# A change to a kernel

A Trainium2 kernel in raw Bass. Each change is traced through the code before it is run; then its result is given, and at the end why.

## The inputs

From the reference program:

~~~python
kernel_name = 'mk_adj_preln_d2_adj_512_d3a94c'
~~~

The reference program's inputs, by name, type and shape:

~~~text
x: float32 [128, 128, 512]
adj: bool [128, 128, 128]
L0_gnn_map_w: float32 [512, 512]
L0_gnn_map_b: float32 [512]
L0_gnn_q_w: float32 [512, 512]
L0_gnn_q_b: float32 [512]
L0_gnn_k_w: float32 [512, 512]
L0_gnn_k_b: float32 [512]
L0_gnn_gcn_map_w: float32 [512, 512]
L0_gnn_gcn_map_b: float32 [512]
L0_gnn_gcn_W: float32 [64, 64]
L1_gnn_Wq: float32 [512, 256]
L1_gnn_Wk: float32 [512, 256]
L1_gnn_Wv: float32 [512, 256]
L1_gnn_Wo: float32 [256, 512]
L1_gnn_bo: float32 [512]
~~~

## The kernel

This version passes the check below. Parts that the changes do not touch are left out, as marked.

~~~python
from contextlib import ExitStack
import numpy as np
import concourse.bass as bass
from concourse import mybir
from concourse.alu_op_type import AluOpType as ALU
ACT = mybir.ActivationFunctionType
AX_X = mybir.AxisListType.X
F32 = mybir.dt.float32
F32R = mybir.dt.float32r
BF16 = mybir.dt.bfloat16
F16 = mybir.dt.float16
I32 = mybir.dt.int32
U8 = mybir.dt.uint8
P = 128
B, D = 128, 512
KT = D // P
QUAD = 4
GROUPS = B // QUAD
DH = 64
H0, H1 = 8, 4
PAIRS0, PAIRS1 = H0 // 2, H1 // 2
INNER = H1 * DH
HB = 4
RING = 20
VW = DH + 2
F16_SCALE = 2.0 ** 14
H_NORM2 = float(D)
EXPONENT_BITS = 0x7F800000
THRESHOLD = 0.1
SCALE = DH ** -0.5
# ... lines 31 to 39 left out
LN_OPS = 5 + 4 * NEWTON
SCALE_STEPS = 6
NORM_OPS = 3 + 4 * NEWTON
BASE = 2
def count(n):
    return BASE + n
# ... lines 46 to 68 left out
    first = count(LN_OPS * (first_graph // 2))
# ... lines 70 to 91 left out
def power_of_two(nc, dve, chain, first, bound2, y, scale, inverse, exponent, least=1e-30):
# ... lines 93 to 96 left out
    nc.vector.tensor_scalar(y, y, F16_SCALE, None, ALU.mult).then_inc(chain, 1)
    dve.wait_ge(chain, first + 3)
    nc.vector.tensor_tensor(scale.bitcast(I32), y.bitcast(I32), exponent, ALU.bitwise_and).then_inc(chain, 1)
    dve.wait_ge(chain, first + 4)
    nc.vector.reciprocal(inverse, scale).then_inc(chain, 1)
    dve.wait_ge(chain, first + 5)
def column_norms(nc, out, ones, squares, kts):
    for kt in range(kts):
        last = nc.tensor.matmul(out, ones, squares[:, kt], start=(kt == 0), stop=(kt == kts - 1))
    return last
def small_constants(nc, consts, sem):
    for n, value in enumerate((-0.5, 1.5, LN_EPS, -1.0)):
        ins = nc.gpsimd.memset(consts[:, n], value)
    ins.then_inc(sem, 1)
def split_products(pe, out, lhs_hi, lhs_lo, rhs_hi, rhs_lo, kts):
    last = None
    n = 0
    for kt in range(kts):
        for a, b in ((lhs_hi, rhs_hi), (lhs_hi, rhs_lo), (lhs_lo, rhs_hi)):
# ... lines 116 to 126 stand in the diff
            return ctx.enter_context(nc.sbuf_tensor(name, shape, dt))
        def bank(name):
            return ctx.enter_context(nc.psum_tensor(name, [P, 512], F32))
        def sem(name):
            return ctx.enter_context(nc.semaphore(name))
        w_hi = {k: sb(f"w{k}_hi", [P, KT, D], F16) for k in "qkmv"}
        w_lo = {k: sb(f"w{k}_lo", [P, KT, D], F16) for k in "qkmv"}
        space = sb("space", [P, 2 * QUAD * 2 * D], F16)[:]
        stage = {k: space[:, n * 2 * KT * D:(n + 1) * 2 * KT * D].bitcast(F32).rearrange("p (k n) -> p k n", k=KT)
# ... lines 136 to 142 stand in the diff
        kb = sb("kb", [P, KT])
        bcols = sb("bcols", [P, 4, KT])
        qk = next_layer["room"]
        q_sb = qk[:, 0:2 * KT * D].rearrange("p (g b n) -> p g b n", g=2, b=KT)
        k_sb = qk[:, 2 * KT * D:4 * KT * D].rearrange("p (g b n) -> p g b n", g=2, b=KT)
        raw = [qk[:, n * KT * D:(n + 1) * KT * D].rearrange("p (k n) -> p k n", k=KT) for n in range(5)]
        raw_mapT, raw_map, raw_q, raw_k, raw_g = raw
        gw_bd = qk[:, 5 * KT * D:5 * KT * D + P]
        gb_rows = qk[:, 5 * KT * D + P:5 * KT * D + P + KT * P].rearrange("p (k n) -> p k n", k=KT)
        stage["m"] = raw_mapT
        h16 = sb("h16", [P, 2, 2 * D], F16)
        n16 = sb("n16", [P, 2, 2 * D], F16)
        xg = next_layer["xg"]
# ... lines 156 to 162 stand in the diff
        ones_col = sb("ones_col", [P, 1])
        nT = space.rearrange("p (g j k n) -> p g j k n", g=2, j=QUAD, k=2 * KT)
        v32 = sb("v32", [P, 2, D])
        v_hi = sb("v_hi", [P, 2, QUAD, H0 * VW], F16)
# ... lines 167 to 174 stand in the diff
        mask = sb("mask", [P, 2, QUAD, P], BF16)
        bound = sb("bound", [P, 2, QUAD])
        negmax = sb("negmax", [P, 2, HB])
        zsum = sb("zsum", [P, 4, HB])
        probs = sb("probs", [P, HB, P])
        cprobs = sb("cprobs", [P, HB, P])
        c16 = sb("c16", [P, 2, 2, HB, P], F16)
        cpT = sb("cpT", [P, 4, 2 * HB, P], F16)
# ... lines 183 to 204 stand in the diff
        cpT_loaded = [sem(f"cpT_loaded{n}") for n in range(2)]
        pj_ready, s_ready, av_ready = pe_sems = [sem(n) for n in ("pj_ready", "s_ready", "av_ready")]
        relu_done, hhi_done, q_done, k_done, sq_done, nhi_done, exp_done, cph_done, vhi_done = act_sems = [
            sem(n) for n in ("relu_done", "hhi_done", "q_done", "k_done", "sq_done", "nhi_done", "exp_done", "cph_done",
                             "vhi_done")]
        bn_done, sum_done, n_done, epi_chain, hlo_done, m_done, v_done, nlo_done, negmax_done, cp_done, cpl_done = dve_sems = [
            sem(n) for n in ("bn_done", "sum_done", "n_done", "epi_chain", "hlo_done", "m_done", "v_done",
                             "nlo_done", "negmax_done", "cp_done", "cpl_done")]
# ... lines 213 to 219 stand in the diff
        block = ctx.enter_context(nc.Block())
        @block.sync
        def _(sp):
            def load_weight(dst, src, loaded):
                sp.dma_start(dst, src.rearrange("(k p) n -> p k n", p=P)).then_inc(loaded, 16)
            def load_graph(g, j):
                if g:
                    sp.wait_ge(relu_done, count(QUAD * (g - 1) + j + 1))
# ... lines 228 to 245 stand in the diff
                sp.wait_ge(hlo_done, count(QUAD * g + j + 1))
                if g >= 2:
                    sp.wait_ge(pj_ready, count(16 * (g - 1)))
# ... lines 249 to 254 left out
            def transpose_p(n):
# ... lines 256 to 258 left out
                sp.dma_start_transpose(cpT[:, n % 4], c16[:, n % 2].rearrange("p s h n -> p (s h n)")).then_inc(
# ... lines 260 to 263 left out
            def store(t, j):
                sp.wait_ge(res_done, count(QUAD * t + j + 1))
                sp.dma_start(x1t[t, j], o_sb[:, j % 2]).then_inc(o_stored[j % 2], 16)
            for j in range(QUAD):
                transpose_h(0, j)
            for j in range(QUAD):
# ... lines 270 to 275 stand in the diff
                load_graph(2, j)
            def group(t):
                proj, ahead = t + 1 < GROUPS, t + 2 < GROUPS
                for u in range(8):
                    if not proj and u == 2:
# ... lines 281 to 283 left out
                        for n in range(QUAD):
                            sp.dma_start(xg[:, n], x1t[0, n]).then_inc(next_layer["x_loaded"][n], 16)
                        sp.wait_ge(s_ready, count(8 * (GROUPS - 1)))
                        for (dst, loaded), w in zip(next_layer["weights"], next_weights):
                            sp.dma_start(dst, w.rearrange("(k p) n -> p k n", p=P)).then_inc(loaded, 16)
# ... lines 289 to 308 left out
        @block.gpsimd
        def _(pool):
# ... lines 311 to 324 stand in the diff
                if t >= 2:
                    pool.wait_ge(negmax_done, count(2 * QUAD * (t - 1)))
                    pool.wait_ge(epi_chain, count(EPI_OPS * 2 * QUAD * (t - 1)))
                nc.gpsimd.tensor_scalar(bound[:, par, :], mask_u8[:, par, :, 0], EXCLUDED, THRESHOLD_SCALED, ALU.mult, ALU.add)
                nc.gpsimd.tensor_scalar(mask[:, par], mask_u8[:, par], NEG0, None, ALU.mult).then_inc(mask_ready, 1)
            def head_norms(g, j):
                pool.wait_ge(sum_done, count(QUAD * g + j + 2))
                n2, r, a, vh = (norm_st[:, n, j:j + 2] for n in range(4))
                minus_half, three_halves = (consts[:, n].rearrange("p (j h) -> p j h", j=2) for n in range(2))
                link = chained(pool, norm_chain, count(NORM_OPS * (2 * g + j // 2)), NORM_OPS)
                link(nc.gpsimd.tensor_scalar(n2, n2, NORM_EPS2, None, ALU.max))
                rsqrt_steps(nc, link, r, n2, vh, a, minus_half, three_halves)
            def normalise(g, j):
                heads = m_sb[:, j].rearrange("p (h c) -> p h c", h=H0)
                pool.wait_ge(norm_chain, count(NORM_OPS * (2 * g + j // 2 + 1)))
                nc.gpsimd.tensor_tensor(heads, heads, norm_st[:, 1, j].unsqueeze(2).to_broadcast([P, H0, DH]),
                                        ALU.mult).then_inc(n_done, 1)
            def v_low(g, j):
                dst, high = (v[:, g % 2, j].rearrange("p (h c) -> p h c", h=H0)[:, :, 0:DH] for v in (v_lo, v_hi))
                pool.wait_ge(vhi_done, count(QUAD * g + j + 1))
                nc.gpsimd.tensor_tensor(dst, v32[:, j % 2].rearrange("p (h c) -> p h c", h=H0), high,
                                        ALU.subtract).then_inc(vlo_done, 1)
            def add_residual(t, j):
                pool.wait_ge(xres_loaded[j % 2], 16 * (2 * t + j // 2 + 1))
                pool.wait_ge(epi_chain, count(EPI_OPS * (8 * t + 2 * j + 2)))
                nc.gpsimd.tensor_tensor(o_sb[:, j % 2], o_sb[:, j % 2], xres[:, j % 2], ALU.add).then_inc(res_done, 1)
# ... lines 351 to 367 stand in the diff
                    if proj and 1 <= u <= QUAD:
                        v_low(t + 1, u - 1)
                    if proj and u in (2, 4):
                        head_norms(t + 1, u - 2)
                        normalise(t + 1, u - 2)
                        normalise(t + 1, u - 1)
# ... lines 374 to 386 left out
        def _(act):
            for s in act_sems:
                act.sem_inc(s, BASE)
            def relu(g, j):
                act.wait_ge(ln_chain, count(LN_OPS * (2 * g + j // 2 + 1)))
                act.wait_ge(hlo_done, count(QUAD * g + j - 1))
                nc.scalar.activation(h32[:, j % 2], xg[:, j], ACT.Relu, bias=ln_st[:, j, 11:12],
                                     scale=ln_st[:, j, 10:11]).then_inc(relu_done, 1)
            def h_high(g, j):
                act.wait_ge(relu_done, count(QUAD * g + j + 1))
# ... lines 397 to 408 stand in the diff
                act.wait_ge(sum_done, count(QUAD * g + j))
                nc.scalar.activation(sq[:], m_sb[:, j], ACT.Square).then_inc(sq_done, 1)
            def n_high(g, j):
                act.wait_ge(n_done, count(QUAD * g + j + 1))
                act.wait_ge(nT_loaded[j % 2], 16 * (2 * g + j // 2))
                nc.scalar.activation(n16[:, j % 2, 0:D], m_sb[:, j], ACT.Copy, scale=F16_SCALE).then_inc(nhi_done, 1)
            def v_high(g, j):
                act.wait_ge(v_done, count(QUAD * g + j + 1))
                dst = v_hi[:, g % 2, j].rearrange("p (h c) -> p h c", h=H0)[:, :, 0:DH]
                nc.scalar.copy(dst, v32[:, j % 2].rearrange("p (h c) -> p h c", h=H0)).then_inc(vhi_done, 1)
            def exps(n):
# ... lines 420 to 423 left out
                for hh in range(HB):
                    i = slot(hh)
                    last = nc.scalar.activation(probs[:, i], probs[:, i], ACT.Exp, bias=negmax[:, u % 2, i:i + 1], scale=-1.0,
                                                accum_out=zsum[:, u % 4, hh:hh + 1])
                last.then_inc(exp_done, 1)
            def p_high(n):
                act.wait_ge(cp_done, count(n + 1))
                act.wait_ge(cpT_loaded[n % 2], 16 * (n // 2))
                nc.scalar.activation(c16[:, n % 2, 0], cprobs[:], ACT.Copy, scale=F16_SCALE).then_inc(cph_done, 1)
# ... lines 433 to 464 stand in the diff
                for u in range(8):
                    n = 8 * t + u
                    if proj and 1 <= u <= QUAD:
                        square(t + 1, u - 1)
                        v_high(t + 1, u - 1)
# ... lines 470 to 484 left out
        def _(dve):
            for s in (*dve_sems, next_layer["bn_done"]):
                dve.sem_inc(s, BASE)
            nc.vector.memset(gb_rows, 0.0).then_inc(prep_zero, 1)
            def stats(g, j):
                dve.wait_ge(x_loaded[j], 16 * (g + 1))
                row_stats(nc, dve, xg[:, j], ln_st[:, j], bn_done, count(2 * (QUAD * g + j)))
            def h_low(g, j):
                dve.wait_ge(hhi_done, count(QUAD * g + j + 1))
# ... lines 494 to 506 stand in the diff
                    dve.wait_ge(n_done, count(QUAD * (g - 1) + j + 1))
                nc.vector.tensor_reduce(norm_st[:, 0, j], sq[:].rearrange("p (h c) -> p h c", h=H0), AX_X,
                                        ALU.add).then_inc(sum_done, 1)
            def n_low(g, j):
                dve.wait_ge(nhi_done, count(QUAD * g + j + 1))
                nc.vector.scalar_tensor_tensor(n16[:, j % 2, D:], m_sb[:, j], F16_SCALE, n16[:, j % 2, 0:D], ALU.mult,
                                               ALU.subtract).then_inc(nlo_done, 1)
# ... lines 514 to 531 left out
            def epilogue(n):
                t, u = divmod(n, 8)
                j, half = u // 2, u % 2
                first = count(EPI_OPS * n)
# ... lines 536 to 538 left out
                nc.vector.scalar_tensor_tensor(den, zsum[:, u % 4], v_den[:], av[:, :, DH], ALU.mult,
                                               ALU.add).then_inc(epi_chain, 1)
                dve.wait_ge(epi_chain, first + 1)
                nc.vector.reciprocal(rec, den).then_inc(epi_chain, 1)
                dve.wait_ge(epi_chain, first + 2)
                if half == 0:
                    dve.wait_ge(o_stored[j % 2], BASE + 16 * (2 * t + j // 2))
# ... lines 546 to 560 stand in the diff
                             w_st[:, n, 3:4], exponent[:], least)
            def weight_low(n, kind):
# ... lines 563 to 621 stand in the diff
                for u in range(8):
                    n = 8 * t + u
                    select_similar(n)
                    if ahead and 3 <= u < 3 + QUAD:
                        h_low(t + 2, u - 3)
                    if proj and 4 <= u:
                        n_low(t + 1, u - 4)
# ... lines 629 to 646 left out
                    if not proj and 2 <= u < 2 + QUAD:
                        j = u - 2
                        dve.wait_ge(next_layer["x_loaded"][j], 16)
# ... lines 650 to 655 left out
        def _(pe):
            for s in pe_sems:
                pe.sem_inc(s, BASE)
            def by_channel(kind, g, b, out):
                cols = slice(b * P, (b + 1) * P)
                split_products(nc.tensor, out, lambda k: w_hi[kind][:, k, cols], lambda k: w_lo[kind][:, k, cols],
                               lambda k: hT[:, g % 2, k, :], lambda k: hT[:, g % 2, KT + k, :], KT).then_inc(pj_ready, 1)
            def by_node(kind, g, j, out):
                cols = slice(j * P, (j + 1) * P)
                split_products(nc.tensor, out, lambda k: hT[:, g % 2, k, cols], lambda k: hT[:, g % 2, KT + k, cols],
# ... lines 666 to 694 stand in the diff
                cols = slice(j * P, (j + 1) * P)
                if u < 2:
                    pe.wait_ge(q_done, count(QUAD * t + 2 * u + 2))
                    pe.wait_ge(k_done, count(QUAD * t + 2 * u + 2))
# ... lines 699 to 702 left out
                for pl in range(2):
                    pr = 2 * half + pl
                    for b in range(2):
                        rows = slice(DH * b, DH * b + DH)
                        nc.tensor.matmul(ps_s[n % 2][:, b, pl * P:(pl + 1) * P], q_sb[rows, t % 2, pr, cols], k_sb[rows, t % 2, pr, cols],
                                         start=True, stop=True)
                for pl in range(2):
                    pr = 2 * half + pl
                    for i, (x_part, y_part) in enumerate(((0, 0), (0, 1), (1, 0))):
                        for b in range(2):
                            rows = slice(DH * b, DH * b + DH)
                            mm = nc.tensor.matmul(ps_c[n % 2][:, b, pl * P:(pl + 1) * P], nT[rows, t % 2, j, KT * x_part + pr],
                                                  nT[rows, t % 2, j, KT * y_part + pr], start=(i == 0), stop=(i == 2))
                mm.then_inc(s_ready, 1)
            def weigh_values(n):
# ... lines 718 to 722 left out
                for hh in range(HB):
                    hd = HB * half + hh
                    for i, (probs_part, v_part) in enumerate(((0, v_hi), (0, v_lo), (1, v_hi))):
# ... lines 726 to 775 stand in the diff
            def group(t):
                proj = t + 1 < GROUPS
                for u in range(8):
                    n = 8 * t + u
                    if proj and u < QUAD:
                        project_m(t + 1, u)
                    elif proj:
# ... lines 783 to 795 left out
def layer1(nc, prepared, x1, adj, bo, out):
    with ExitStack() as ctx:
        def sb(name, shape, dt=F32):
            return ctx.enter_context(nc.sbuf_tensor("l1_" + name, shape, dt))
        def bank(name):
            return ctx.enter_context(nc.psum_tensor("l1_" + name, [P, 512], F32))
        def sem(name):
            return ctx.enter_context(nc.semaphore("l1_" + name))
# ... lines 804 to 806 left out
        squares = {k: sb(f"w{k}_squares", [P, *s], BF16) for k, s in widths.items()}
        w_st = sb("w_st", [P, 4, 4])
        unscale = {k: w_st[:, n, 3:4] for n, k in enumerate("qkvo")}
        exponent = sb("exponent", [P, 1], I32)
        ones = sb("ones", [P, P], BF16)
        raw = {k: dst for k, (dst, _) in zip("qkvo", prepared["weights"])}
        bo_rows = sb("bo_rows", [P, D])
        q_sb = sb("q_sb", [P, 2, PAIRS1, QUAD * P])
        k_sb = sb("k_sb", [P, 2, PAIRS1, QUAD * P])
        v_hi = sb("v_hi", [P, 2, QUAD, INNER], F16)
        v_lo = sb("v_lo", [P, 2, QUAD, INNER], F16)
# ... lines 818 to 829 left out
        probs = sb("probs", [P, HB, P])
# ... lines 831 to 836 left out
        o_sb = sb("o_sb", [P, 2, D])
        ps_s = ctx.enter_context(nc.psum_tensor("l1_ps_s", [P, 2, 512], F32))
        ps_av, ps_o = bank("ps_av"), bank("ps_o")
        ps_pj = [bank("ps_pj0"), bank("ps_pj1")]
# ... lines 841 to 846 left out
        s_consts, prep_hi, prep_lo = sem("s_consts"), sem("prep_hi"), sem("prep_lo")
        squares_done, norm_ready, scale_chain, prep_ones = (
            sem(n) for n in ("squares_done", "norm_ready", "scale_chain", "prep_ones"))
# ... lines 850 to 853 left out
        relu_done, hhi_done, q_done, k_done, vhi_done, exp_done, phi_done, ahi_done = act_sems = [
            sem(n) for n in ("relu_done", "hhi_done", "q_done", "k_done", "vhi_done", "exp_done", "phi_done", "ahi_done")]
# ... lines 856 to 929 left out
            def h_low(i):
                pool.wait_ge(hhi_done, count(i + 1))
                nc.gpsimd.tensor_tensor(h16[:, i % 2, D:], h32[:, i % 2], h16[:, i % 2, 0:D],
                                        ALU.subtract).then_inc(hlo_done, 1)
# ... lines 934 to 961 left out
            def relu(i):
                st = ln_st[:, i % (2 * QUAD)]
                act.wait_ge(ln_chain, count(LN_OPS * (i // 2 + 1)))
                act.wait_ge(hlo_done, count(i - 1))
                nc.scalar.activation(h32[:, i % 2], row(i), ACT.Relu, bias=st[:, 11:12], scale=st[:, 10:11]).then_inc(relu_done, 1)
            def h_high(i):
                act.wait_ge(relu_done, count(i + 1))
                act.wait_ge(hT_loaded[i % 2], 16 * (i // 2))
                nc.scalar.copy(h16[:, i % 2, 0:D], h32[:, i % 2]).then_inc(hhi_done, 1)
# ... lines 971 to 977 left out
            def v_high(i):
                act.wait_ge(vp_ready, count(i + 1))
                if i >= 2 * QUAD:
                    act.wait_ge(av_ready, count(i - 2 * QUAD + 1))
                nc.scalar.copy(v_hi[:, i // QUAD % 2, i % QUAD], ps_pj[1][:, 0:INNER]).then_inc(vhi_done, 1)
# ... lines 983 to 1038 left out
            def stats(i):
                loaded, value = row_loaded(i)
                dve.wait_ge(loaded, value)
                row_stats(nc, dve, row(i), ln_st[:, i % (2 * QUAD)], bn_done, count(2 * i))
            def h_low(i):
                dve.wait_ge(hhi_done, count(i + 1))
                nc.vector.tensor_tensor(h16[:, i % 2, D:], h32[:, i % 2], h16[:, i % 2, 0:D],
                                        ALU.subtract).then_inc(hlo_done, 1)
# ... lines 1047 to 1056 left out
            def normalise(n):
                dve.wait_ge(exp_done, count(n + 1))
                nc.vector.reciprocal(rec[:], zsum[:, n % 2]).then_inc(rec_done, 1)
                dve.wait_ge(rec_done, count(n + 1))
                nc.vector.tensor_tensor(nprobs[:], probs[:], rec[:].unsqueeze(2).to_broadcast([P, HB, P]),
                                        ALU.mult).then_inc(np_done, 1)
# ... lines 1063 to 1141 left out
            def project_v(i):
                g, j = divmod(i, QUAD)
                pe.wait_ge(vlo_done, count(i))
                cols = slice(j * P, (j + 1) * P)
                split_products(nc.tensor, ps_pj[1][:, 0:INNER], lambda k: hT[:, g % 2, k, cols], lambda k: hT[:, g % 2, KT + k, cols],
                               lambda k: w_hi["v"][:, k, :], lambda k: w_lo["v"][:, k, :], KT).then_inc(vp_ready, 1)
# ... lines 1148 to 1209 left out
def build(nc, ap):
    x1 = nc.dram_tensor("x1_scratch", (B, P, D), F32, kind="Internal").ap()
    with ExitStack() as ctx:
        room = ctx.enter_context(nc.sbuf_tensor("room", [P, 2 * KT * D + 2 * KT * 2 * D], F32))
        keys = 4 * KT * D
        spaces = [room[:, keys + n * KT * INNER:keys + (n + 1) * KT * INNER] for n in range(4)]
        prepared = {
# ... lines 1217 to 1223 stand in the diff
            "bn_done": ctx.enter_context(nc.semaphore("l1_bn_done")),
            "ln_chain": ctx.enter_context(nc.semaphore("l1_ln_chain")),
        }
        layer0(nc, prepared, [ap["wq"], ap["wk"], ap["wv"], ap["wo"]], ap["x"], ap["adj"], ap["map_w"], ap["map_wT"], ap["map_b"], ap["q_wT"], ap["q_b"], ap["k_wT"], ap["k_b"],
               ap["gmap_w"], ap["gmap_b"], ap["gcn_WT"], x1)
# ... lines 1229 to 1246 left out
~~~

## The check

Each version is built for the chip and then run in the instruction-level simulator with its race detector on. The run must end, and the outputs must be finite and agree with the reference within bounds. A version can fail by a data race, a semaphore race, a deadlock, NaN or inf, wrong values, a read of memory that it has not written, or a refusal by the build. The simulator fills memory that was never written with NaN and refuses most reads of bytes that still belong to an earlier tile.

## Change 1, to the kernel above

~~~diff
--- before.py
+++ after.py
@@ -116,11 +116,6 @@
             last = pe.matmul(out, a(kt), b(kt), start=(n == 0), stop=(n == 3 * kts - 1))
             n += 1
     return last
-def identity(nc, pool, matrix, s_ident):
-    nc.gpsimd.memset(matrix, 0.0).then_inc(s_ident, 1)
-    pool.wait_ge(s_ident, 1)
-    nc.gpsimd.affine_select(out=matrix, in_=matrix, compare_op=ALU.not_equal, fill=1.0, base=0,
-                            pattern=[[-1, P]], channel_multiplier=1).then_inc(s_ident, 1)
 def layer0(nc, next_layer, next_weights, x, adj, map_w, map_wT, map_b, q_wT, q_b, k_wT, k_b, gmap_w, gmap_b, gcn_WT, x1):
     with ExitStack() as ctx:
         def sb(name, shape, dt=F32):
@@ -136,7 +131,6 @@
                  for n, k in enumerate("qk")}
         hT = sb("hT", [P, 2, 2 * KT, QUAD * P], F16)
         stage["v"] = hT[:, 1].rearrange("p k n -> p (k n)").bitcast(F32).rearrange("p (k n) -> p k n", k=KT)
-        ident = next_layer["ident"]
         mb = sb("mb", [P, D])
         vb = sb("vb", [P, D])
         qb = sb("qb", [P, KT])
@@ -156,7 +150,6 @@
         h32 = sb("h32", [P, 2, D])
         ln_st = next_layer["ln_st"][:, 0:QUAD]
         m_sb = sb("m_sb", [P, QUAD, D])
-        bias_rows = m_sb[:, 0:2]
         sq = sb("sq", [P, D])
         norm_st = sb("norm_st", [P, 4, QUAD, H0])
         consts = sb("consts", [P, 4, 2 * H0])
@@ -167,8 +160,8 @@
         v_lo = sb("v_lo", [P, 2, QUAD, H0 * VW], F16)
         v_den = sb("v_den", [P, 1])
         w_st = sb("w_st", [P, 4, 4])
-        unscale = {k: w_st[:, n, 3:4] for n, k in enumerate("qkvm")}
-        v_scale = w_st[:, 2, 2:4]
+        unscale = {k: w_st[:, n, 3:4] for n, k in enumerate("mvqk")}
+        v_scale = w_st[:, 1, 2:4]
         exponent = sb("exponent", [P, 1], I32)
         ones = sb("ones", [P, P], BF16)
         mask_u8 = sb("mask_u8", [P, 2, QUAD, P], U8)
@@ -183,22 +176,27 @@
         epi_st = sb("epi_st", [P, 2, HB])
         xres = sb("xres", [P, 2, D])
         o_sb = sb("o_sb", [P, 2, D])
-        squares = [t.rearrange("p a n -> p (a n)").bitcast(BF16).rearrange("p (k n) -> p k n", k=KT)
-                   for t in (o_sb[:], m_sb[:, 2:4])]
+        bias_rows = [t[:].rearrange("p h n -> p (h n)") for t in (probs, cprobs)]
+        squares = {k: t.rearrange("p s h n -> p (s h n)").bitcast(BF16).rearrange("p (k n) -> p k n", k=KT)
+                   for k, t in (("m", cpT[:, 0:2]), ("v", cpT[:, 2:4]), ("q", c16[:].rearrange("p a s h n -> p a (s h) n")), ("k", cpT[:, 0:2]))}
         ps_sc = [ctx.enter_context(nc.psum_tensor(f"ps_sc{n}", [P, 2, 512], F32)) for n in range(2)]
         ps_s = [both[:, :, 0:2 * P] for both in ps_sc]
         ps_c = [both[:, :, 2 * P:] for both in ps_sc]
         ps_av = [bank("ps_av0"), bank("ps_av1")]
         ps_pj = [bank("ps_pj0"), bank("ps_pj1")]
-        ps_norm = [ps_av[1][:], ps_sc[1][:, 0], ps_sc[1][:, 1], ps_av[0][:]]
+        ps_norm = {"m": ps_av[0][:], "v": ps_av[1][:], "q": ps_sc[1][:, 0], "k": ps_sc[1][:, 1]}
+        ps_bias = {"q": ps_av[0][:, 0:KT], "k": ps_av[1][:, 0:KT]}
         const_loaded = sem("const_loaded")
         x_loaded = [sem(f"x_loaded{j}") for j in range(QUAD)]
         mapT_loaded, map_loaded, q_loaded, k_loaded, g_loaded = (sem(f"{n}_loaded") for n in ("mapT", "map", "q", "k", "g"))
         mask_loaded = [sem(f"mask_loaded{n}") for n in range(2)]
         xres_loaded = [sem(f"xres_loaded{n}") for n in range(2)]
         o_stored = [sem(f"o_stored{n}") for n in range(2)]
-        s_ident, prep_zero, prep_mm, prep_stage, prep_hi, prep_lo, prep_bias, prep_done = (
-            sem(n) for n in ("s_ident", "prep_zero", "prep_mm", "prep_stage", "prep_hi", "prep_lo", "prep_bias", "prep_done"))
+        s_ident, prep_zero, prep_mm, prep_stage, prep_hi, prep_lo, prep_done = (
+            sem(n) for n in ("s_ident", "prep_zero", "prep_mm", "prep_stage", "prep_hi", "prep_lo", "prep_done"))
+        gw_loaded, vb_chain, vb_ready = sem("gw_loaded"), sem("vb_chain"), sem("vb_ready")
+        bias_chain = {k: sem(f"{k}b_chain") for k in "qk"}
+        bias_ready = {k: sem(f"{k}b_ready") for k in "qk"}
         squares_done, norm_ready, scale_chain = sem("squares_done"), sem("norm_ready"), sem("scale_chain")
         hT_loaded = [sem(f"hT_loaded{n}") for n in range(2)]
         nT_loaded = [sem(f"nT_loaded{n}") for n in range(2)]
@@ -213,7 +211,12 @@
         mask_ready, res_done, ln_chain, norm_chain, vlo_done = pool_sems = [
             sem(n) for n in ("mask_ready", "res_done", "ln_chain", "norm_chain", "vlo_done")]
         EPI_OPS = 3
-        BIAS_STEPS = 1 + 2 * KT + 4
+        def projected(kind, g, n):
+            if g == 0:
+                return count(KT * "mvqk".index(kind) + n + 1)
+            return count(16 * g + {"m": 1, "v": 2, "q": 9, "k": 10}[kind] + 2 * n)
+        def projection_bank(kind, g, n):
+            return ps_pj[(n if g == 0 else "mvqk".index(kind)) % 2]
         adjt = adj.rearrange("(g j) p d -> g p j d", j=QUAD)
         x1t = x1.rearrange("(g j) p d -> g j p d", j=QUAD)
         xrt = x.rearrange("(g j) p d -> g j p d", j=QUAD)
@@ -228,18 +231,21 @@
                 sp.dma_start(xg[:, j], xrt[g, j]).then_inc(x_loaded[j], 16)
             for j in range(QUAD):
                 load_graph(0, j)
+            sp.wait_ge(prep_zero, 2)
+            for n in range(2):
+                sp.dma_start(gw_bd[DH * n:DH * n + DH, DH * n:DH * n + DH], gcn_WT).then_inc(gw_loaded, 16)
+            def load_columns(n, b, loaded):
+                with nc.allow_non_contiguous_dma("512 floats, once"):
+                    sp.dma_start(bcols[:, n, :], b.rearrange("(k p) -> p k", p=P)).then_inc(loaded, 16)
+            load_columns(3, gmap_b, gw_loaded)
+            load_weight(raw_mapT, map_wT, mapT_loaded)
+            load_weight(raw_g, gmap_w, g_loaded)
             load_weight(raw_map, map_w, map_loaded)
             load_weight(raw_q, q_wT, q_loaded)
+            sp.dma_start(mb[:], map_b.partition_broadcast(P)).then_inc(const_loaded, 16)
+            for n, b in enumerate((map_b, q_b, k_b)):
+                load_columns(n, b, const_loaded)
             load_weight(raw_k, k_wT, k_loaded)
-            sp.dma_start(mb[:], map_b.partition_broadcast(P)).then_inc(const_loaded, 16)
-            for n, b in enumerate((map_b, q_b, k_b, gmap_b)):
-                with nc.allow_non_contiguous_dma("512 floats, once"):
-                    sp.dma_start(bcols[:, n, :], b.rearrange("(k p) -> p k", p=P)).then_inc(const_loaded, 16)
-            sp.wait_ge(prep_zero, 2)
-            for n in range(2):
-                sp.dma_start(gw_bd[DH * n:DH * n + DH, DH * n:DH * n + DH], gcn_WT).then_inc(const_loaded, 16)
-            load_weight(raw_g, gmap_w, g_loaded)
-            load_weight(raw_mapT, map_wT, mapT_loaded)
             for n in range(2):
                 sp.dma_start(mask_u8[:, n], adjt[n]).then_inc(mask_loaded[n], 16)
             def transpose_h(g, j):
@@ -270,6 +276,7 @@
                 load_graph(1, j)
             load_residual(0, 0)
             load_residual(0, 1)
+            sp.wait_ge(prep_lo, 3)
             for j in range(QUAD):
                 transpose_n(0, j)
                 transpose_h(1, j)
@@ -311,14 +318,11 @@
             for s in (*pool_sems, *o_stored, next_layer["ln_chain"]):
                 pool.sem_inc(s, BASE)
             nc.gpsimd.memset(gw_bd, 0.0).then_inc(prep_zero, 1)
-            identity(nc, pool, ident[:], s_ident)
-            nc.gpsimd.memset(v_hi[:], 1.0)
-            nc.gpsimd.memset(v_lo[:], 0.0)
             nc.gpsimd.memset(ones[:], 1.0)
+            nc.gpsimd.memset(ones_col[:], 1.0)
             nc.gpsimd.memset(exponent[:], EXPONENT_BITS).then_inc(s_ident, 1)
-            nc.gpsimd.memset(ones_col[:], 1.0)
             small_constants(nc, consts, s_ident)
-            pool.wait_ge(s_ident, 4)
+            pool.wait_ge(s_ident, 2)
             def convert_mask(t):
                 par = t % 2
                 pool.wait_ge(mask_loaded[par], 16 * (t // 2 + 1))
@@ -351,17 +355,18 @@
             def factors(g, j, width):
                 layer_norm_factors(nc, pool, bn_done, ln_chain, QUAD * g + j, width, ln_st, consts)
             factors(0, 0, QUAD)
+            nc.gpsimd.memset(v_hi[:], 1.0).then_inc(s_ident, 1)
+            nc.gpsimd.memset(v_lo[:], 0.0).then_inc(s_ident, 1)
             convert_mask(0)
-            pool.wait_ge(prep_mm, 3 * KT + 2)
-            pool.wait_ge(prep_lo, 4)
+            pool.wait_ge(s_ident, 4)
+            for j in (0, 2):
+                head_norms(0, j)
+                normalise(0, j)
+                normalise(0, j + 1)
             pool.wait_ge(mask_ready, count(1))
             factors(1, 0, QUAD)
             for j in range(QUAD):
                 v_low(0, j)
-                if j % 2:
-                    head_norms(0, j - 1)
-                    normalise(0, j - 1)
-                    normalise(0, j)
             def group(t):
                 proj, ahead = t + 1 < GROUPS, t + 2 < GROUPS
                 for u in range(8):
@@ -397,12 +402,12 @@
                 act.wait_ge(hT_loaded[j % 2], 16 * (2 * g + j // 2))
                 nc.scalar.copy(h16[:, j % 2, 0:D], h32[:, j % 2]).then_inc(hhi_done, 1)
             def q_copy(g, b):
-                act.wait_ge(pj_ready, count(16 * g + 8 + 2 * b + 1))
-                nc.scalar.activation(q_sb[:, g % 2, b], ps_pj[0][:], ACT.Identity, bias=qb[:, b:b + 1],
+                act.wait_ge(pj_ready, projected("q", g, b))
+                nc.scalar.activation(q_sb[:, g % 2, b], projection_bank("q", g, b)[:], ACT.Identity, bias=qb[:, b:b + 1],
                                      scale=unscale["q"]).then_inc(q_done, 1)
             def k_copy(g, b):
-                act.wait_ge(pj_ready, count(16 * g + 8 + 2 * b + 2))
-                nc.scalar.activation(k_sb[:, g % 2, b], ps_pj[1][:], ACT.Identity, bias=kb[:, b:b + 1],
+                act.wait_ge(pj_ready, projected("k", g, b))
+                nc.scalar.activation(k_sb[:, g % 2, b], projection_bank("k", g, b)[:], ACT.Identity, bias=kb[:, b:b + 1],
                                      scale=unscale["k"]).then_inc(k_done, 1)
             def square(g, j):
                 act.wait_ge(m_done, count(QUAD * g + j + 1))
@@ -433,32 +438,51 @@
             def weight_high(n, kind):
                 act.wait_ge(scale_chain, SCALE_STEPS * (n + 1) - 1)
                 nc.scalar.activation(w_hi[kind][:], stage[kind], ACT.Copy, scale=w_st[:, n, 2:3]).then_inc(prep_hi, 1)
-            for n, kind in enumerate(["q"] * KT + ["k"] * KT + ["v"] * KT):
-                if n < QUAD:
-                    relu(0, n)
-                    h_high(0, n)
+            def stage_product(kind, kt):
+                n = KT * "vqk".index(kind) + kt
                 act.wait_ge(prep_mm, n + 1)
-                nc.scalar.activation(stage[kind][:, n % KT, :], ps_pj[n % 2][:], ACT.Copy,
+                nc.scalar.activation(stage[kind][:, kt, :], ps_sc[0][:, n % 2], ACT.Copy,
                                      scale=SCALE if kind == "q" else 1.0).then_inc(prep_stage, 1)
-                if n in (KT - 1, 2 * KT - 1):
-                    act.wait_ge(prep_stage, n + 1)
-                    nc.scalar.activation(squares[n // KT], stage[kind], ACT.Square).then_inc(squares_done, 1)
-                if n == 2 * KT - 1:
-                    weight_high(0, "q")
-            weight_high(1, "k")
-            weight_high(2, "v")
-            weight_high(3, "m")
-            act.wait_ge(prep_bias, BIAS_STEPS)
+            def weight_squares(kind):
+                act.wait_ge(prep_stage, KT * ("vqk".index(kind) + 1))
+                if kind == "k":
+                    act.wait_ge(norm_ready, 1)
+                nc.scalar.activation(squares[kind], stage[kind], ACT.Square).then_inc(squares_done, 1)
+            for j in range(QUAD):
+                relu(0, j)
+                h_high(0, j)
+            weight_high(0, "m")
+            for j in range(KT):
+                stage_product("v", j)
+            weight_squares("v")
+            square(0, 0)
+            weight_high(1, "v")
+            for j in range(KT):
+                if j:
+                    square(0, j)
+                stage_product("q", j)
+            weight_squares("q")
+            act.wait_ge(s_ident, 4)
+            v_high(0, 0)
+            weight_high(2, "q")
+            for j in range(1, QUAD):
+                v_high(0, j)
+            for j in range(KT):
+                n_high(0, j)
+                stage_product("k", j)
+                relu(1, j)
+                h_high(1, j)
+            weight_squares("k")
             act.wait_ge(prep_done, 1)
-            for j in range(QUAD):
-                square(0, j)
-                v_high(0, j)
+            act.wait_ge(bias_ready["q"], 2)
+            q_copy(0, 0)
+            q_copy(0, 1)
+            weight_high(3, "k")
+            q_copy(0, 2)
+            q_copy(0, 3)
+            act.wait_ge(bias_ready["k"], 1)
             for b in range(KT):
-                relu(1, b)
-                h_high(1, b)
-                q_copy(0, b)
                 k_copy(0, b)
-                n_high(0, b)
             exps(0)
             def group(t):
                 proj, ahead = t + 1 < GROUPS, t + 2 < GROUPS
@@ -494,13 +518,13 @@
                 nc.vector.tensor_tensor(h16[:, j % 2, D:], h32[:, j % 2], h16[:, j % 2, 0:D],
                                         ALU.subtract).then_inc(hlo_done, 1)
             def m_copy(g, j):
-                dve.wait_ge(pj_ready, count(16 * g + 2 * j + 1))
-                nc.vector.scalar_tensor_tensor(m_sb[:, j], ps_pj[0][:], unscale["m"], mb[:], ALU.mult,
+                dve.wait_ge(pj_ready, projected("m", g, j))
+                nc.vector.scalar_tensor_tensor(m_sb[:, j], projection_bank("m", g, j)[:], unscale["m"], mb[:], ALU.mult,
                                                ALU.add).then_inc(m_done, 1)
             def v_copy(g, j):
-                dve.wait_ge(pj_ready, count(16 * g + 2 * j + 2))
+                dve.wait_ge(pj_ready, projected("v", g, j))
                 dve.wait_ge(vlo_done, count(QUAD * g + j - 1))
-                nc.vector.tensor_tensor(v32[:, j % 2], ps_pj[1][:], vb[:], ALU.add).then_inc(v_done, 1)
+                nc.vector.tensor_tensor(v32[:, j % 2], projection_bank("v", g, j)[:], vb[:], ALU.add).then_inc(v_done, 1)
             def head_sums(g, j):
                 dve.wait_ge(sq_done, count(QUAD * g + j + 1))
                 if g:
@@ -546,15 +570,16 @@
                 dst = o_sb[:, j % 2, half * HB * DH:(half + 1) * HB * DH].rearrange("p (h c) -> p h c", h=HB)
                 nc.vector.scalar_tensor_tensor(dst, av[:, :, 0:DH], 0.0, rec.unsqueeze(2).to_broadcast([P, HB, DH]),
                                                ALU.max, ALU.mult).then_inc(epi_chain, 1)
-            for j in range(QUAD):
-                stats(0, j)
-            def mapped_bias(row, raw_w, first):
-                nc.vector.tensor_scalar(row, raw_w[:, 0], bcols[:, 0, 0:1], None, ALU.mult).then_inc(prep_bias, 1)
+            def mapped_bias(n, kind, raw_w):
+                chain = bias_chain[kind]
+                row = bias_rows[n]
+                nc.vector.tensor_scalar(row, raw_w[:, 0], bcols[:, 0, 0:1], None, ALU.mult).then_inc(chain, 1)
                 for kt in range(1, KT):
-                    dve.wait_ge(prep_bias, first + kt)
+                    dve.wait_ge(chain, kt)
                     nc.vector.scalar_tensor_tensor(row, raw_w[:, kt], bcols[:, 0, kt:kt + 1], row, ALU.mult,
-                                                   ALU.add).then_inc(prep_bias, 1)
+                                                   ALU.add).then_inc(chain, 1)
             def weight_scale(n, norms, least=1e-30):
+                dve.wait_ge(norm_ready, n + 1)
                 nc.vector.tensor_reduce(w_st[:, n, 0:1], norms, AX_X, ALU.max).then_inc(scale_chain, 1)
                 dve.wait_ge(scale_chain, SCALE_STEPS * n + 1)
                 power_of_two(nc, dve, scale_chain, SCALE_STEPS * n + 1, w_st[:, n, 0:1], w_st[:, n, 1:2], w_st[:, n, 2:3],
@@ -563,59 +588,70 @@
                 dve.wait_ge(prep_hi, n + 1)
                 nc.vector.scalar_tensor_tensor(w_lo[kind][:], stage[kind], w_st[:, n, 2:3], w_hi[kind][:], ALU.mult,
                                                ALU.subtract).then_inc(prep_lo, 1)
-            for n in range(QUAD):
-                h_low(0, n)
-            dve.wait_ge(const_loaded, 16 * 7)
+            for j in range(QUAD):
+                stats(0, j)
+            dve.wait_ge(gw_loaded, 16 * 3)
             dve.wait_ge(prep_zero, 2)
             for b in range(KT):
                 ins = nc.vector.tensor_scalar(gb_rows[:, b], gb_rows[:, b], bcols[:, 3, b:b + 1], None, ALU.add)
-            ins.then_inc(prep_bias, 1)
+            ins.then_inc(vb_chain, 1)
+            dve.wait_ge(mapT_loaded, 16)
+            nc.vector.tensor_tensor(squares["m"], stage["m"], stage["m"], ALU.mult).then_inc(squares_done, 1)
+            h_low(0, 0)
+            h_low(0, 1)
+            dve.wait_ge(s_ident, 1)
+            weight_scale(0, ps_norm["m"])
+            h_low(0, 2)
+            h_low(0, 3)
+            weight_low(0, "m")
+            dve.wait_ge(vb_ready, 1)
+            nc.vector.tensor_copy(vb[:], ps_pj[1][:]).then_inc(vb_chain, 1)
+            dve.wait_ge(vb_chain, 2)
+            nc.vector.scalar_tensor_tensor(v32[:, 0], vb[:], 1.0 / H_NORM2, vb[:], ALU.mult, ALU.mult).then_inc(vb_chain, 1)
+            dve.wait_ge(const_loaded, 16 * 4)
+            m_copy(0, 0)
+            dve.wait_ge(vb_chain, 3)
+            dve.wait_ge(norm_ready, 2)
+            nc.vector.tensor_tensor(v32[:, 0], ps_norm["v"], v32[:, 0], ALU.add).then_inc(vb_chain, 1)
+            dve.wait_ge(vb_chain, 4)
+            m_copy(0, 1)
+            weight_scale(1, v32[:, 0], 1.0)
+            m_copy(0, 2)
+            nc.vector.tensor_scalar(vb[:], vb[:], v_scale[:, 0:1], None, ALU.mult).then_inc(vb_chain, 1)
+            nc.vector.tensor_scalar(v_den[:], v_scale[:, 0:1], F16_SCALE, None, ALU.mult).then_inc(vb_chain, 1)
+            weight_low(1, "v")
+            m_copy(0, 3)
             dve.wait_ge(q_loaded, 16)
-            mapped_bias(bias_rows[:, 0], raw_q, 1)
+            mapped_bias(0, "q", raw_q)
+            head_sums(0, 0)
+            head_sums(0, 1)
+            for j in range(QUAD):
+                stats(1, j)
+            head_sums(0, 2)
+            head_sums(0, 3)
             dve.wait_ge(k_loaded, 16)
-            mapped_bias(bias_rows[:, 1], raw_k, 1 + KT)
-            dve.wait_ge(norm_ready, 1)
-            weight_scale(0, ps_norm[0])
-            weight_low(0, "q")
-            dve.wait_ge(norm_ready, 2)
-            weight_scale(1, ps_norm[1])
-            dve.wait_ge(prep_stage, 3 * KT)
-            nc.vector.tensor_tensor(squares[0], stage["v"], stage["v"], ALU.mult).then_inc(squares_done, 1)
-            dve.wait_ge(mapT_loaded, 16)
-            nc.vector.tensor_tensor(squares[1], stage["m"], stage["m"], ALU.mult).then_inc(squares_done, 1)
-            weight_low(1, "k")
-            dve.wait_ge(prep_mm, 3 * KT + 2)
-            nc.vector.tensor_tensor(qb[:], ps_sc[0][:, 0, 0:KT], bcols[:, 1], ALU.add).then_inc(prep_bias, 1)
-            nc.vector.tensor_tensor(kb[:], ps_sc[0][:, 0, KT:2 * KT], bcols[:, 2], ALU.add).then_inc(prep_bias, 1)
-            dve.wait_ge(prep_bias, BIAS_STEPS - 2)
-            nc.vector.tensor_scalar(qb[:], qb[:], SCALE, None, ALU.mult).then_inc(prep_bias, 1)
-            nc.vector.tensor_copy(vb[:], ps_sc[0][:, 1]).then_inc(prep_bias, 1)
-            dve.wait_ge(prep_bias, BIAS_STEPS)
-            nc.vector.scalar_tensor_tensor(sq[:], vb[:], 1.0 / H_NORM2, vb[:], ALU.mult, ALU.mult).then_inc(prep_bias, 1)
-            dve.wait_ge(prep_bias, BIAS_STEPS + 1)
-            dve.wait_ge(norm_ready, 3)
-            nc.vector.tensor_tensor(sq[:], ps_norm[2], sq[:], ALU.add).then_inc(prep_bias, 1)
-            dve.wait_ge(prep_bias, BIAS_STEPS + 2)
-            weight_scale(2, sq[:], 1.0)
-            weight_low(2, "v")
-            nc.vector.tensor_scalar(vb[:], vb[:], v_scale[:, 0:1], None, ALU.mult).then_inc(prep_bias, 1)
-            dve.wait_ge(norm_ready, 4)
-            weight_scale(3, ps_norm[3])
-            weight_low(3, "m")
-            dve.wait_ge(prep_bias, BIAS_STEPS + 3)
-            dve.wait_ge(prep_lo, 4)
-            nc.vector.tensor_scalar(v_den[:], v_scale[:, 0:1], F16_SCALE, None, ALU.mult)
+            mapped_bias(1, "k", raw_k)
+            dve.wait_ge(s_ident, 3)
+            dve.wait_ge(vb_chain, 6)
             ones_cols = v_hi[:].rearrange("p g j (h c) -> p (g j h) c", c=VW)[:, :, DH:]
             nc.vector.tensor_scalar(ones_cols, ones_cols, v_scale[:, 0:1], None, ALU.mult).then_inc(prep_done, 1)
-            for j in range(QUAD):
-                stats(1, j)
-            for j in range(QUAD):
-                m_copy(0, j)
-                v_copy(0, j)
-                head_sums(0, j)
+            v_copy(0, 0)
+            weight_scale(2, ps_norm["q"])
+            v_copy(0, 1)
+            weight_low(2, "q")
+            v_copy(0, 2)
+            v_copy(0, 3)
+            dve.wait_ge(bias_ready["q"], 1)
+            nc.vector.tensor_tensor(qb[:], ps_bias["q"], bcols[:, 1], ALU.add).then_inc(bias_chain["q"], 1)
+            dve.wait_ge(bias_chain["q"], KT + 1)
+            nc.vector.tensor_scalar(qb[:], qb[:], SCALE, None, ALU.mult).then_inc(bias_ready["q"], 1)
             for b in range(KT):
+                n_low(0, b)
                 h_low(1, b)
-                n_low(0, b)
+            dve.wait_ge(bias_chain["k"], KT + 1)
+            nc.vector.tensor_tensor(kb[:], ps_bias["k"], bcols[:, 2], ALU.add).then_inc(bias_ready["k"], 1)
+            weight_scale(3, ps_norm["k"])
+            weight_low(3, "k")
             row_max(0)
             def group(t):
                 proj, ahead = t + 1 < GROUPS, t + 2 < GROUPS
@@ -666,29 +702,38 @@
                                lambda k: w_hi[kind][:, k, :], lambda k: w_lo[kind][:, k, :], KT).then_inc(pj_ready, 1)
             def project_m(g, j):
                 pe.wait_ge(hT_loaded[j % 2], 16 * (2 * g + j // 2 + 1))
-                if j == 0:
+                if g == 0:
+                    pe.wait_ge(m_done, count(j - 1))
+                elif j == 0:
                     pe.wait_ge(q_done, count(QUAD * g))
+                    pe.wait_ge(k_done, count(QUAD * g - 1))
                 else:
                     pe.wait_ge(m_done, count(QUAD * g + j))
-                by_node("m", g, j, ps_pj[0][:])
+                by_node("m", g, j, projection_bank("m", g, j)[:])
             def project_v(g, j):
-                if j == 0:
+                if g == 0:
+                    pe.wait_ge(*((m_done, count(QUAD - 1 + j)) if j < 2 else (v_done, count(j - 1))))
+                elif j == 0:
                     pe.wait_ge(k_done, count(QUAD * g))
                 else:
                     pe.wait_ge(v_done, count(QUAD * g + j))
-                by_node("v", g, j, ps_pj[1][:])
+                by_node("v", g, j, projection_bank("v", g, j)[:])
             def project_q(g, b):
-                if b == 0:
+                if g == 0:
+                    pe.wait_ge(*((v_done, count(QUAD - 1 + b)) if b < 2 else (q_done, count(b - 1))))
+                elif b == 0:
                     pe.wait_ge(m_done, count(QUAD * g + QUAD))
                 else:
                     pe.wait_ge(q_done, count(QUAD * g + b))
-                by_channel("q", g, b, ps_pj[0][:])
+                by_channel("q", g, b, projection_bank("q", g, b)[:])
             def project_k(g, b):
-                if b == 0:
+                if g == 0:
+                    pe.wait_ge(*((q_done, count(QUAD - 1 + b)) if b < 2 else (k_done, count(b - 1))))
+                elif b == 0:
                     pe.wait_ge(v_done, count(QUAD * g + QUAD))
                 else:
                     pe.wait_ge(k_done, count(QUAD * g + b))
-                by_channel("k", g, b, ps_pj[1][:])
+                by_channel("k", g, b, projection_bank("k", g, b)[:])
             def scores(n):
                 t, u = divmod(n, 8)
                 j, half = u // 2, u % 2
@@ -726,50 +771,68 @@
                         mm = nc.tensor.matmul(ps_av[n % 2][:, hh * P:hh * P + VW], cpT[:, n % 4, HB * probs_part + slot(hh)],
                                               v_part[:, t % 2, j, hd * VW:(hd + 1) * VW], start=(i == 0), stop=(i == 2))
                 mm.then_inc(av_ready, 1)
-            def norms(n, out):
+            def norms(n, kind):
                 pe.wait_ge(squares_done, n + 1)
-                column_norms(nc, out, ones[:], squares[n % 2], KT).then_inc(norm_ready, 1)
-            pe.wait_ge(s_ident, 4)
-            for n in range(3 * KT):
-                if n == KT + 2:
-                    norms(0, ps_norm[0])
-                if n == 0:
-                    pe.wait_ge(map_loaded, 16)
-                    pe.wait_ge(q_loaded, 16)
-                if n == KT:
-                    pe.wait_ge(k_loaded, 16)
-                if n == 2 * KT:
-                    pe.wait_ge(g_loaded, 16)
-                    pe.wait_ge(const_loaded, 16 * 7)
+                column_norms(nc, ps_norm[kind], ones[:], squares[kind], KT).then_inc(norm_ready, 1)
+            def product(kind, kt):
+                n = KT * "vqk".index(kind) + kt
                 if n >= 2:
                     pe.wait_ge(prep_stage, n - 1)
-                out = ps_pj[n % 2]
-                rows = slice((n % KT) * P, (n % KT + 1) * P)
-                if n < 2 * KT:
-                    rhs = raw_q if n < KT else raw_k
-                    for mk in range(KT):
-                        mm = nc.tensor.matmul(out[:], raw_map[:, mk, rows], rhs[:, mk, :], start=(mk == 0), stop=(mk == KT - 1))
-                else:
+                out = ps_sc[0][:, n % 2]
+                rows = slice(kt * P, (kt + 1) * P)
+                if kind == "v":
                     for pr in range(PAIRS0):
                         mm = nc.tensor.matmul(out[:, pr * P:(pr + 1) * P], raw_g[:, pr, rows], gw_bd, start=True, stop=True)
+                else:
+                    rhs = raw_q if kind == "q" else raw_k
+                    for mk in range(KT):
+                        mm = nc.tensor.matmul(out, raw_map[:, mk, rows], rhs[:, mk, :], start=(mk == 0), stop=(mk == KT - 1))
                 mm.then_inc(prep_mm, 1)
-            norms(1, ps_norm[1])
-            pe.wait_ge(prep_bias, 1 + 2 * KT)
-            for n in range(2 * KT):
-                cols = slice((n % KT) * P, (n % KT + 1) * P)
-                mm = nc.tensor.matmul(ps_sc[0][:, 0, n:n + 1], bias_rows[:, n // KT, cols], ones_col[:], start=True, stop=True)
-            mm.then_inc(prep_mm, 1)
+            def bias_columns(n, kind):
+                pe.wait_ge(scale_chain, SCALE_STEPS * n + 1)
+                pe.wait_ge(bias_chain[kind], KT)
+                for kt in range(KT):
+                    mm = nc.tensor.matmul(ps_bias[kind][:, kt:kt + 1], bias_rows[n][:, kt * P:(kt + 1) * P], ones_col[:],
+                                          start=True, stop=True)
+                mm.then_inc(bias_ready["q"] if kind == "q" else bias_chain["k"], 1)
+            pe.wait_ge(s_ident, 2)
+            norms(0, "m")
+            pe.wait_ge(g_loaded, 16)
+            pe.wait_ge(gw_loaded, 16 * 3)
+            for kt in range(KT):
+                product("v", kt)
+            pe.wait_ge(vb_chain, 1)
             for pr in range(PAIRS0):
-                mm = nc.tensor.matmul(ps_sc[0][:, 1, pr * P:(pr + 1) * P], gb_rows[:, pr, :], gw_bd, start=True, stop=True)
-            mm.then_inc(prep_mm, 1)
-            norms(2, ps_norm[2])
-            norms(3, ps_norm[3])
+                mm = nc.tensor.matmul(ps_pj[1][:, pr * P:(pr + 1) * P], gb_rows[:, pr, :], gw_bd, start=True, stop=True)
+            mm.then_inc(vb_ready, 1)
+            pe.wait_ge(prep_lo, 1)
+            project_m(0, 0)
+            norms(1, "v")
+            pe.wait_ge(vb_chain, 2)
+            for j in range(1, QUAD):
+                project_m(0, j)
+            pe.wait_ge(map_loaded, 16)
+            pe.wait_ge(q_loaded, 16)
+            for kt in range(KT):
+                product("q", kt)
+            bias_columns(0, "q")
+            pe.wait_ge(prep_lo, 2)
+            pe.wait_ge(vb_chain, 5)
+            project_v(0, 0)
+            norms(2, "q")
+            for j in range(1, QUAD):
+                project_v(0, j)
+            pe.wait_ge(k_loaded, 16)
+            for kt in range(KT):
+                product("k", kt)
+            bias_columns(1, "k")
+            pe.wait_ge(prep_lo, 3)
+            project_q(0, 0)
+            norms(3, "k")
+            for b in range(1, KT):
+                project_q(0, b)
             pe.wait_ge(prep_lo, 4)
-            for j in range(QUAD):
-                project_m(0, j)
-                project_v(0, j)
             for b in range(KT):
-                project_q(0, b)
                 project_k(0, b)
             pe.wait_ge(prep_done, 1)
             scores(0)
@@ -1217,7 +1280,6 @@
             "room": room,
             "weights": [(spaces[n].rearrange("p (k n) -> p k n", k=k), ctx.enter_context(nc.semaphore(f"l1_w{n}_loaded")))
                         for n, k in enumerate((KT, KT, KT, PAIRS1))],
-            "ident": ctx.enter_context(nc.sbuf_tensor("ident", [P, P], F32)),
             "xg": ctx.enter_context(nc.sbuf_tensor("xg", [P, QUAD, D], F32)),
             "ln_st": ctx.enter_context(nc.sbuf_tensor("ln_st", [P, 2 * QUAD, 12], F32)),
             "x_loaded": [ctx.enter_context(nc.semaphore(f"l1_first_loaded{j}")) for j in range(QUAD)],
~~~

### Trace

1. The hunks, in order.
- `identity` and the `ident` tensor go (64 KiB in all, 512 bytes per partition).
- `bias_rows` moves from `m_sb` to `probs`/`cprobs`; `squares` moves from `o_sb`/`m_sb` to `cpT` and `c16`.
- `unscale` and `w_st` are reordered to m, v, q, k. `ps_norm` becomes av0, av1, sc1[0], sc1[1]; `ps_bias` uses av0 and av1.
- `prep_bias` is split into `vb_chain`, `vb_ready`, `bias_chain`, `bias_ready`, and `gw_loaded` is new. `projected` and `projection_bank` are new.
- SP: loads reordered, `wait_ge(prep_lo, 3)` added. Pool: v memsets later, head norms earlier. ACT, DVE, PE: prologue interleaved with group 0's projections.

2. Removed names. `ident` has no reader in the printed lines other than `identity`. Layer 1 has lines left out, so a use there cannot be excluded, but none is printed. SBUF shrinks and no new tensor appears.

3. New views. `cpT[:, 0:2]` holds 2·8·128 = 2048 two-byte values, exactly KT·D = 4·512. `c16` as `p a (s h) n` is 2·8·128 as well. `probs` is 4·128 = 512 fp32, one bias row. `ps_sc[0][:, n % 2]` is one 2 KiB bank. The shapes agree. The new PSUM reads are on ACT and DVE, with at most one PSUM tensor each; Pool receives none.

4. Loads. `gw_loaded` gets two `gcn_WT` blocks and `load_columns(3, ...)`, 48 in all, and both waits are `16 * 3`. `const_loaded` gets `mb` and three columns, 64, matched by `16 * 4`. Both are full totals, so partial completion cannot satisfy them. SP's `prep_zero, 2` needs the Pool and DVE memsets, which precede any wait on those engines apart from none of consequence.

5. Constants. Pool sets `s_ident` to 1 after `exponent`, 2 after the constants, 3 after `v_hi`, 4 after `v_lo`. DVE waits for 1 before using `exponent`; PE waits for 2, later than `ones` and `ones_col`; DVE waits for 3 before scaling `ones_cols`; ACT waits for 4 before `v_high`. Each number matches its writer. Could `v_high(0, 0)` meet the `ones_cols` write? It touches columns 0:DH, the other DH:, and `v_copy(0, 0)` follows the `ones_cols` instruction on DVE.

6. `squares_done`: DVE gives 1 (m), ACT gives 2, 3, 4 (v, q, k). Can ACT's v arrive first? ACT first runs `weight_high(0, "m")`, waiting for `scale_chain` 5, which needs `norm_ready` 1, which needs `squares_done` 1. No. k reuses m's `cpT[:, 0:2]`: `act.wait_ge(norm_ready, 1)` orders it after the PE's read.

7. Opening trips. DVE: `stats(0, 0..3)`, gb rows, m squares, `h_low(0, 0)` and `(0, 1)`. ACT: `relu(0, 2)` needs `hlo_done` count(1), `relu(0, 3)` count(2); both precede `weight_scale(0)` on DVE. `h_low(0, 2)` and `(0, 3)` follow, then `weight_low(0)` waits for `prep_hi` 1, from ACT after its fourth `h_high`. No cycle. `h_high(0, 2)` needs `transpose_h(0, 0)`, behind SP loads that need only `prep_zero`.

8. Bank reuse.
- `ps_pj[1]` holds the vb product; DVE copies it (`vb_chain` 2), and PE waits for 2 before `project_m(0, 1)`, which takes bank 1.
- av0: norm m is read by the first reduce; `bias_columns(0, "q")` waits for `scale_chain` 1.
- av1: norm v is read by the add at `vb_chain` 4; `bias_columns(1, "k")` waits for `scale_chain` 7, whose reduce comes after DVE's wait for 4.
- sc0: `product` n waits for `prep_stage` n−1, so stage n−2 has left bank n % 2; with n = 2 that is stage 0, with n = 11 stage 9.
- sc1: norms q and k lie in its two separate banks; `scores(1)` follows PE's `prep_lo` 4, after both reduces.
The Trainium skill's PSUM page makes the bank the unit to guard, and these waits guard banks.

9. Group 0 projections alternate banks by n. m: j = 2 waits `m_done` count(1), j = 3 count(2). v: j = 0 waits `m_done` count(3), the m_2 copy out of bank 0; j = 1 count(4); j = 2 `v_done` count(1). q and k repeat this. The counts `4 * index + n + 1` match PE's order m, v, q, k. For g = 1, m takes bank 0, last used by k_2: `k_done, count(QUAD * g - 1)` is count(3), and `q_done` count(4) covers q. v takes bank 1, last used by k_3: count(4). Later groups keep the 16g + 1, 2, 9, 10 spacing.

10. Is there a deadlock in the middle? `weight_high(1, "v")` follows `square(0, 0)`, which needs `m_copy(0, 0)`; that precedes DVE's wait for `norm_ready` 2. `project_m(0, 3)` needs `m_copy(0, 1)`, before `weight_scale(1)`. `square(0, 1)` needs `sum_done` count(1) from `head_sums(0, 0)`, which waits only for `sq_done` of square 0. `square(0, 3)` needs `head_sums(0, 2)`, behind `stats(1, j)`; those loads need `relu_done` of group 0 and stand on SP behind `transpose_h(0, j)`, whose `h_low(0, j)` are earlier on DVE. `v_copy(0, 2)` needs `v_low(0, 0)`: Pool first needs `sum_done` of four graphs and `bn_done` of group 1, all earlier on DVE. `v_copy(0, 3)` needs `v_high(0, 1)`, after `weight_high(2)`, whose `scale_chain` 17 comes from `weight_scale(2)` before it on DVE.

11. The k stretch. `n_high(0, 2)` needs `transpose_n(0, 0)`, which needs `prep_lo` 3 and `n_low(0, 0)`. DVE reaches it after `bias_ready["q"]` 1, from a PE instruction before `project_v`. `relu(1, 2)` needs `h_low(1, 0)`, next on DVE. `h_high(1, 3)` needs `transpose_h(1, 1)`, after `transpose_n(0, 1)` on SP; both inputs exist by then. `weight_squares("k")` opens PE's `norms(3)`. `project_q(0, 2)` and `(0, 3)` need q copies 0 and 1, which ACT runs before `weight_high(3)`. DVE reaches `weight_scale(3)` once `bias_chain["k"]` is 5. The chain advances.

12. Shared bytes. `nT` group 0 is `stage["q"]`, and `hT[:, 1]` is `stage["v"]`; SP's `prep_lo` 3 follows both low halves. `stage["k"]` is the other half, `nT` group 1, written only after `n_low(1, ...)`, behind `weight_low(3)` on DVE. `q_copy(0)` overwrites `raw_mapT` after `prep_lo` 1. `k_copy(0)` overwrites `raw_q`; `bias_ready["k"]` comes after DVE's q rows, and `pj_ready` after PE's q products. `probs` and `cprobs` are reused after `s_ready`, later than the bias matmuls on PE, which completes matmuls in order per the skill's TensorE page.

13. Same-engine dependencies. `vb_chain` 3 is waited for before `v32[:, 0]` is added to, 4 before its reduce, 6 before `vb` and `v_den` are used. qb waits for `bias_chain["q"]` KT+1 before scaling. `bias_ready["q"]` is raised by PE and then by DVE after DVE waited for PE's 1; `bias_chain["k"]` by DVE four times, then by PE after waiting for 4. No wait can be met by the wrong increment.

14. `w_st` indices: `v_scale` is row 1, `weight_scale(1)` is v, `unscale` follows "mvqk". SCALE multiplies staged q and qb, not k. The values match the old computation.

15. Nothing printed fails. The riskiest access is group 1's first projection over the bank of k_2, closed by `pe.wait_ge(k_done, count(QUAD * g - 1))`. What remains is the left-out lines and the long interleaving. The forecast is a pass.

Verdict before the run: it passes the check (chance of passing: 83 in 100).

### Result

The version passed the check. It also gave the right result on a Trainium2 chip.

## Why change 1 passed

A near version failed with a data race:

~~~text
RaceCondition: Single-core race (core 0)
READ(sq) without proper synchronization with prior op WRITE(sq) which is Activation instruction #15, but this READ is only synchronized with Activation instructions through #14.
Prior Instruction I-6654 : ACT Activation wait:S[sum_done]>=2 out=[dt.float32@sq_set:[[512, 128], [1, 512]]] in=[dt.float32@m_sb_set:[[2048, 128], [1, 512]], 0, 1, 0] func=ActivationFunctionType.Square  update:S[sq_done]++1
Current Instruction I-11595 : DVE TensorTensor wait:S[norm_ready]>=2 out=[dt.float32@sq_set:[[512, 128], [1, 512]]] in=[dt.float32@ps_av1_set:[[512, 128], [1, 512]], dt.float32@sq_set:[[512, 128], [1, 512]]] op=AluOpType.add  update:S[vb_chain]++1
~~~

From that version to this one:

~~~diff
--- before.py
+++ after.py
@@ -608,13 +608,13 @@
             nc.vector.tensor_copy(vb[:], ps_pj[1][:]).then_inc(vb_chain, 1)
             dve.wait_ge(vb_chain, 2)
-            nc.vector.scalar_tensor_tensor(sq[:], vb[:], 1.0 / H_NORM2, vb[:], ALU.mult, ALU.mult).then_inc(vb_chain, 1)
+            nc.vector.scalar_tensor_tensor(v32[:, 0], vb[:], 1.0 / H_NORM2, vb[:], ALU.mult, ALU.mult).then_inc(vb_chain, 1)
             dve.wait_ge(const_loaded, 16 * 4)
             m_copy(0, 0)
             dve.wait_ge(vb_chain, 3)
             dve.wait_ge(norm_ready, 2)
-            nc.vector.tensor_tensor(sq[:], ps_norm["v"], sq[:], ALU.add).then_inc(vb_chain, 1)
+            nc.vector.tensor_tensor(v32[:, 0], ps_norm["v"], v32[:, 0], ALU.add).then_inc(vb_chain, 1)
             dve.wait_ge(vb_chain, 4)
             m_copy(0, 1)
-            weight_scale(1, sq[:], 1.0)
+            weight_scale(1, v32[:, 0], 1.0)
             m_copy(0, 2)
             nc.vector.tensor_scalar(vb[:], vb[:], v_scale[:, 0:1], None, ALU.mult).then_inc(vb_chain, 1)
~~~

The prologue could most easily have broken in the value-bias scratch. DVE forms the squared `vb` term, adds `ps_norm["v"]` and reduces the result, while ACT has already begun group 0. `m_copy(0, 0)` sits between the write and the add, and it releases `square(0, 0)`, which writes `sq`.

The near version kept the scratch in `sq[:]`. Its message names that pair: I-6654 is the ACT Square waiting `sum_done>=2`, which is count(0) with `BASE = 2`, so `square(0, 0)`. I-11595 is the DVE add waiting `norm_ready>=2` and reading `sq`. The Square waits for `m_done`, but nothing makes the add wait for the Square. By the code, the Square could replace the scratch before the add reads it.

Here the line is `nc.vector.tensor_tensor(v32[:, 0], ps_norm["v"], v32[:, 0], ALU.add)`. The next writer of `v32[:, 0]` is `v_copy(0, 0)`, later on DVE, after `weight_scale(1, v32[:, 0], 1.0)` has waited on `scale_chain` past its reduce. `v_high` and `v_low` read it only after `v_done`. The deciding rule comes from message and code: two engines' accesses to the same bytes of one buffer, at least one of them a write, need a semaphore between them.

The trace in hindsight. The forecast was right. Step 13 came nearest the deciding place: it checked `vb_chain` 3 and 4 around `v32[:, 0]`, but treated only DVE's own dependency. It did not ask which other engine touches the scratch after `m_copy(0, 0)`. Step 15 ranked `k_done, count(QUAD * g - 1)` as riskiest; that wait does hold at count(3) for group 1, but it is not where the near version broke. Step 12's remark on reuse of `probs` and `cprobs` rests partly on left-out lines. For the run made, the pass settles the doubts over the long interleaving, the left-out lines and a remaining use of `ident`.

To carry over. When a prologue is interleaved with the first group's work, check for each scratch buffer whether an instruction placed inside its live range releases another engine to write the same buffer.
